# A change to a kernel

A Trainium2 kernel in raw Bass. Each change is traced through the code before it is run; then its result is given, and at the end why.

## The inputs

From the reference program:

~~~python
kernel_name = 'mk_seq_postln_d1_jaxref_r8_39c0b5'
~~~

The reference program's inputs, by name, type and shape:

~~~text
L0_attn_x: float32 [1, 2048, 128]
L0_attn_W_dq: float32 [64, 128]
L0_attn_W_uq: float32 [128, 64]
L0_attn_W_dkv: float32 [64, 128]
L0_attn_W_uk: float32 [128, 64]
L0_attn_W_uv: float32 [128, 64]
L0_attn_W_o: float32 [128, 128]
L0_ffn_w_router: float32 [128, 8]
L0_ffn_wi: float32 [8, 128, 512]
L0_ffn_wo: float32 [8, 512, 128]
~~~

## The kernel

This version passes the check below. Parts that the changes do not touch are left out, as marked.

~~~python
from contextlib import ExitStack
import numpy as np
import concourse.bass as bass
from concourse import mybir
P = 128
T, C = 2048, 128
HEADS, HD = 16, 8
LAT = 64
QUERIES = 512
SUPERS = T // QUERIES
TILES = T // P
QT = QUERIES // P
HG = 4
GROUPS = HEADS // HG
UNITS = SUPERS * GROUPS
PARTS = 3
COPIES = (PARTS + 2, PARTS)
SPLITS = 3
STORES = (2, 1)
MROW = 126
VC = HD + 1
PRING = 12
SRING = 3
AHEAD = 1
EARLY = 16
LEAD = 5
ITEM_WORK = 2400
RUSH, RUSH_WORK = 20, 3000
LAG = 2
BIG = -1e38
EXPERTS, FF, CAP = 8, 512, 80
MOE_GROUPS = 2
MT = TILES // MOE_GROUPS
SLOTS = EXPERTS * CAP
ZERO_ROW = SLOTS
TRASH = SLOTS + 1
IN_ROWS = TRASH + 2 * MT * P
FC = FF // P
ST = SLOTS // P
PIECE = 2
PIECES = MT // PIECE
BLENDED = 2
BT = BLENDED * PIECE
EPS = 1e-5
F32, BF16, U32 = mybir.dt.float32, mybir.dt.bfloat16, mybir.dt.uint32
ALU = mybir.AluOpType
ACT = mybir.ActivationFunctionType
AX = mybir.AxisListType
def super_of(u):
    return u // GROUPS
def unit_steps(u):
    return QT * (super_of(u) + 1)
STEPS = [(u, j) for u in range(UNITS) for j in range(unit_steps(u))]
FIRST = [sum(unit_steps(v) for v in range(u)) for u in range(UNITS + 1)]
NSTEP = len(STEPS)
def first_query(u, j):
    return P * max(0, j - QT * super_of(u))
def is_diagonal(u, j):
    return j >= QT * super_of(u)
def max_items(u):
    return [(qt, h, c) for qt in range(QT) for h in range(HG) for c in range(super_of(u) + 1)]
ITEMS_BEFORE = [0]
for _u in range(UNITS):
    ITEMS_BEFORE.append(ITEMS_BEFORE[-1] + len(max_items(_u)))
def max_step(u):
    return max(0, FIRST[u] - LEAD - 1)
def item_work(i):
    u, qt, _, c = ALL_ITEMS[i]
    return 60 + (QUERIES if c < super_of(u) else (qt + 1) * P)
# ... lines 70 to 83 left out
ALL_ITEMS = [(u, *it) for u in range(UNITS) for it in max_items(u)]
WOVEN = woven()
for _u in range(AHEAD + 2, UNITS):
    assert ITEMS_BEFORE[_u] not in sum(sum(WOVEN[:max_step(_u - 2) + 2], []), [])
WIDE = max_step(UNITS - 1) + 2
def score_bank(n):
    return n % SRING if n < HG * WIDE else n % (2 * SRING)
def used_before(n):
    return max((m for m in range(max(0, n - 4 * SRING), n) if score_bank(m) == score_bank(n)), default=None)
def schedule():
    out = []
    for u in range(AHEAD, UNITS):
        out.append((max_step(u), "max_rows", u))
        out.append((max_step(u) + 1, "max_turn", u))
    for u in range(UNITS):
        out.append((FIRST[u + 1] - 1 + LAG, "keep_y", u))
    for s in range(SUPERS):
        b = FIRST[GROUPS * (s + 1)] + 3
        for q in range(QT):
            out.append((b + q, "y_turn", QT * s + q))
        out += [(b + 4, "norm_ln", ("attn", s)), (b + 5, "norm_out", ("attn", s))]
        b += 2 * (s < SUPERS - 1)
        out += [(b + 6, "x1_turn", s), (b + 7, "logits", s)]
    for g in range(MOE_GROUPS):
        b = FIRST[2 * GROUPS * (g + 1)] + 3 + 8 + 2 * (g < MOE_GROUPS - 1)
        out += [(b, "top2", g), (b + 1, "count", g), (b + 1, "slots", g)]
        b += 13 if g < MOE_GROUPS - 1 else 2
        if g < MOE_GROUPS - 1:
            out += [(b, "in_turn", (g, 0)), (b + 1, "in_turn", (g, 1))]
            b += 1
        else:
            out += [(b, "one_hot", g), (b, "dispatch", (g, 0)), (b, "dispatch", (g, 1)), (b, "gated", g)]
        out.append((b + 1, "expert_h", (g, 0)))
        for e in range(EXPERTS):
            if e + 1 < EXPERTS:
                out.append((b + 3 + 2 * e, "expert_h", (g, e + 1)))
            out.append((b + 2 + 2 * e + (g == MOE_GROUPS - 1), "expert_o", (g, e)))
        b += 2 * EXPERTS + 2
        out.append((b, "send_back", g))
        if g == MOE_GROUPS - 1:
            out += [(b, "gated_turn", e) for e in range(EXPERTS)]
            out += [(b, "blend", PIECES * g + piece) for piece in range(BLENDED)]
        b = FIRST[UNITS - 1] + 1 if g < MOE_GROUPS - 1 else b + 1
        for piece in range(PIECES):
            k = PIECES * g + piece
            wait = 2 if g < MOE_GROUPS - 1 or piece == 0 else 4
            out += [(b, "combine", k), (b + 1, "norm_ln", ("moe", k)), (b + wait, "norm_out", ("moe", k))]
            b += 3
    return sorted(out, key=lambda x: x[0])
SCHEDULE = schedule()
LAST = max(x[0] for x in SCHEDULE)
TASKS = [[x[1:] for x in SCHEDULE if x[0] == b] for b in range(LAST + 1)]
ORDERED = [x for b in TASKS for x in b]
ITEMS_AFTER = [ITEMS_BEFORE[AHEAD] + EARLY + sum(len(gap) for row in WOVEN[:b + 1] for gap in row) for b in range(NSTEP)]
FILLED = ("max_rows", "y_turn", "norm_out", "logits", "top2", "combine")
CONSUMER = {"max_turn": "scalar", "y_turn": "vector", "x1_turn": "scalar", "logits": "vector", "count": "vector",
            "in_turn": "scalar", "dispatch": "scalar", "gated_turn": "scalar", "blend": "vector", "expert_h": "scalar", "expert_o": "vector"}
TURNS = [x for x in ORDERED if x[0] in CONSUMER]
TURN = {x: n for n, x in enumerate(TURNS)}
TAIL_TURN = sum(1 for b in TASKS[:NSTEP + LAG] for x in b if x[0] in CONSUMER)
TAIL_BANKS = (7, 0, 1, 2, 3, 4, 5)
def bank_of(n):
    return 7 if n < TAIL_TURN else TAIL_BANKS[(n - TAIL_TURN) % len(TAIL_BANKS)]
def emptied(n):
    return sum(1 for m in range(n + 1) if CONSUMER[TURNS[m][0]] == CONSUMER[TURNS[n][0]])
def inputs_from(g, e):
    name = "in_turn" if g < MOE_GROUPS - 1 else "dispatch"
    return TURN[(name, (g, ((e + 1) * CAP - 1) // QUERIES))]
def norm_count(key):
    return [x[1] for x in ORDERED if x[0] == "norm_ln"].index(key) + 1
def norm_slots(kind, k):
    return (0, QT) if kind == "attn" else (k % 2 * PIECE, k % 2 * PIECE + PIECE)
def program(nc, x_d, wdq_d, wuq_d, wdkv_d, wuk_d, wuv_d, wo_d, router_d, wi_d, wo2_d, out_d):
    ctx = ExitStack()
    with ctx:
        def sb(name, shape, dt=F32):
            return ctx.enter_context(nc.sbuf_tensor(name, shape, dt))
        def sem(name):
            return ctx.enter_context(nc.semaphore(name))
        parts_d = [nc.dram_tensor(f"parts_{n}", (COPIES[i], C, T), BF16, kind="Internal").ap() for i, n in enumerate("kq")]
        exp_in_d = nc.dram_tensor("exp_in", (IN_ROWS, C), F32, kind="Internal").ap()
        exp_out_d = [nc.dram_tensor(f"exp_out_{g}", (SLOTS + 1, C), F32, kind="Internal").ap() for g in range(MOE_GROUPS)]
# ... lines 166 to 170 left out
        x1 = sb("x1", [P, TILES, C])
        yT = [sb(f"yT{g}", [P, QUERIES]) for g in range(GROUPS)]
        wi = sb("wi", [P, EXPERTS, FF])
        wo2 = sb("wo2", [P, EXPERTS, FC, C])
# ... lines 175 to 181 left out
        after = kT[:, :, :].rearrange("p h t -> p (h t)")
        hot = [after[:, i * 2 * SLOTS:(i + 1) * 2 * SLOTS].bitcast(F32) for i in range(MT)]
        numbers = after[:, MT * 2 * SLOTS:(MT + 1) * 2 * SLOTS].bitcast(F32)
        first_hot, gated = [[after[:, i * 2 * SLOTS:(i + 1) * 2 * SLOTS].bitcast(F32) for i in range(n, n + BT)]
                            for n in (MT + 1, MT + 1 + BT)]
        dist = first_hot + gated
# ... lines 188 to 191 left out
        router = sb("router", [C, EXPERTS])
        small = wo2[:, :, :, :].rearrange("p e f c -> p (e f c)")[:, T:2 * T]
        def early(i, rows, cols):
            return small[0:rows, i * C:i * C + cols]
        wdq, wuq, wdkv, wuk = early(0, LAT, C), early(1, C, LAT), early(2, LAT, C), early(3, C, LAT)
        wuv, wo, wuqT, woT = early(4, C, LAT), early(5, C, C), early(6, LAT, C), early(7, C, C)
        uq_uk, keffT, veff = early(8, LAT, LAT), early(9, LAT, C), early(10, LAT, C)
        qw, kw, vw = early(11, C, C), early(12, C, C), early(13, C, C)
        ident = sb("ident", [P, P])
        ident16 = sb("ident16", [P, P], BF16)
        ones16 = sb("ones16", [P, P], BF16)
        tri16 = sb("tri16", [P, P], BF16)
        later16 = sb("later16", [P, P], BF16)
        causal = sb("causal", [P, QUERIES])
# ... lines 206 to 213 left out
        res = sb("res", [P, QT, C])
        stats = sb("stats", [P, QT, 6])
        mv = sb("mv", [P, QT, 2])
# ... lines 217 to 219 left out
        rs = sb("rs", [P, QT])
        nt = sb("nt", [P, QT])
        eps = sb("eps", [P, 1])
        half = sb("half", [P, 2 * MT])
        minus_mid = sb("minus_mid", [P, MT])
        radius = sb("radius", [P, MT])
        lg = sb("lg", [P, MT, EXPERTS])
        top = sb("top", [P, MT, 8])
# ... lines 228 to 230 left out
        lgm = sb("lgm", [P, MT, 8])
# ... lines 232 to 237 left out
        slot = sb("slot", [P, 2 * MT])
# ... lines 239 to 247 left out
        ring = ctx.enter_context(nc.psum_tensor("ring", [P, 2 * SRING, QUERIES], F32))
        scT = [ring[:, i, :] for i in range(SRING)]
        sc = [ring[:, SRING + i, :] for i in range(SRING)]
        acc = ctx.enter_context(nc.psum_tensor("acc", [P, QUERIES], F32))
        ms = ctx.enter_context(nc.psum_tensor("ms", [P, QUERIES], F32))
        BANKS = [*scT, *sc, acc[:, :], ms[:, :]]
        s_w = sem("s_w")
        s_router = sem("s_router")
        s_x = [sem(f"s_x{i}") for i in range(SUPERS)]
        s_ffw = sem("s_ffw")
        s_const = sem("s_const")
# ... lines 259 to 285 left out
        turn_made = sem("turn_made")
        empty = {"vector": sem("empty_v"), "scalar": sem("empty_s")}
        attn_kept = sem("attn_kept")
        summed = sem("summed")
        var_ready = sem("var_ready")
        rs_ready = sem("rs_ready")
        x1_done = sem("x1_done")
        lgm_done = sem("lgm_done")
# ... lines 294 to 297 left out
        scattered = sem("scattered")
        numbered = sem("numbered")
        centred = sem("centred")
        dist_made = sem("dist_made")
        hots_made = sem("hots_made")
        gated_made = sem("gated_made")
        ein_in = sem("ein_in")
# ... lines 305 to 307 left out
        out_ready = sem("out_ready")
        s_out = sem("s_out")
        chain = sem("chain")
        def turn_bank(task):
            return BANKS[bank_of(TURN[task])]
        def take_bank(eng, task):
            n = TURN[task]
            before = [m for m in range(n) if bank_of(m) == bank_of(n)]
            if before:
                eng.wait_ge(empty[CONSUMER[TURNS[before[-1]][0]]], emptied(before[-1]))
        def kq_banks(i):
            return (sc[0], sc[1]) if i % 2 == 0 else (acc, ms)
        def moe_rows(k):
            piece = k - PIECES * (MOE_GROUPS - 1)
            if 0 <= piece < BLENDED:
                return blended[:, piece * PIECE:(piece + 1) * PIECE, :]
            return x[:, k * PIECE:(k + 1) * PIECE, :]
        def token_rows(d, a, b):
            return d[a * P:b * P, :].rearrange("(n p) c -> p n c", p=P)
        block = ctx.enter_context(nc.Block())
        @block.sync
        def _(sp):
            for dst, src in ((wuq, wuq_d), (wuk, wuk_d), (wo, wo_d), (wdq, wdq_d), (wuv, wuv_d), (wdkv, wdkv_d)):
                sp.dma_start(dst, src).then_inc(s_w, 16)
            def clear_slots():
                sp.wait_ge(s_const, 3)
                sp.dma_start(exp_in_d[0:SLOTS, :].rearrange("(n p) c -> p n c", p=P),
                             causal[:, 0:C].unsqueeze(1).to_broadcast([P, ST, C])).then_inc(cleared, 16)
                for g in range(MOE_GROUPS):
                    sp.dma_start(exp_out_d[g][ZERO_ROW:ZERO_ROW + 1, :], causal[0:1, 0:C]).then_inc(cleared, 16)
            def store_parts(i, n):
                sp.wait_ge(kq_mid, 2 * i + n + 1)
                sp.wait_ge(kq_lo, 2 * i + n + 1)
                for first in range(0, COPIES[n], PARTS):
                    count = min(PARTS, COPIES[n] - first)
                    sp.dma_start(parts_d[n].rearrange("b c t -> c b t")[:, first:first + count, i * QUERIES:(i + 1) * QUERIES],
                                 split[2 * (i % SPLITS) + n][:, 0:count, :]).then_inc(parts_out[2 * (i % SPLITS) + n], 16)
            def load_products(n, a, b, done, heads=(0, HEADS)):
                lo, hi = heads
                rows = PARTS * HD
                all_rows = parts_d[n].rearrange("b (d h) t -> (b d) h t", h=HEADS)
                dst = kT[:, :, a * QUERIES:b * QUERIES] if n == 0 else qT[a % 2][:, :, :]
                for turn in range(PARTS):
                    first = turn * HD if n == 0 else 0
                    sp.dma_start(dst[turn * rows:(turn + 1) * rows, lo:hi, :],
                                 all_rows[first:first + rows, lo:hi, a * QUERIES:b * QUERIES]).then_inc(done, 16)
# ... lines 354 to 366 left out
            for n in range(2):
                sp.wait_ge(*((s_rows, 2) if n == 0 else (q_rows, 1)))
                sp.wait_ge(parts_out[2 + n], 16 * STORES[n])
                load_products(n, 1, 2, kq_in[1])
            sp.wait_ge(s_rows, SUPERS)
            for i in range(2, SUPERS):
                for n in range(2):
                    store_parts(i, n)
            clear_slots()
            for i in range(2, SUPERS):
                sp.wait_ge(parts_out[2 * (i % SPLITS)], 16 * STORES[0] * (i // SPLITS + 1))
                load_products(0, i, i + 1, kq_in[i])
            for b in range(LAST + 1):
                if b == FIRST[GROUPS]:
                    for i in range(SUPERS):
                        sp.wait_ge(parts_out[2 * (i % SPLITS) + 1], 16 * STORES[1] * (i // SPLITS + 1))
                    sp.wait_ge(v_made, SUPERS)
                    sp.dma_start(wi[:, :, :], wi_d.rearrange("e h f -> h e f")).then_inc(s_ffw, 16)
                    sp.dma_start(wo2[:, :, :, :], wo2_d.rearrange("e (f p) h -> p e f h", p=P)).then_inc(s_ffw, 16)
                for name, arg in TASKS[b]:
                    if name == "max_turn" and arg in (GROUPS + 1, 2 * GROUPS + 1):
                        s = super_of(arg) + 1
                        sp.wait_ge(scT_made, HG * FIRST[GROUPS * (s - 1)])
                        load_products(1, s, s + 1, kq_in[s])
                    if name == "expert_o" and arg[1] in (EXPERTS // 2 - 1, EXPERTS - 1):
                        g, e = arg
                        e0 = e + 1 - EXPERTS // 2
                        sp.wait_ge(o_kept, EXPERTS * g + e + 1)
                        sp.dma_start(exp_out_d[g][e0 * CAP:(e + 1) * CAP, :].rearrange("(e p) h -> p e h", p=CAP),
                                     x[0:CAP, g * MT + e0:g * MT + e + 1, :]).then_inc(o_out, 16)
                    if name == "slots" and arg < MOE_GROUPS - 1:
                        sp.wait_ge(scattered, 16 * 2 * MT)
                        sp.dma_start(ein, exp_in_d[0:SLOTS, :].rearrange("(n p) c -> p n c", p=P)).then_inc(ein_in, 16)
                    if name == "norm_out" and arg[0] == "moe":
# ... lines 401 to 425 left out
            def fill_k(i):
                rows = kT[P // 2:P, :, i * QUERIES:(i + 1) * QUERIES].bitcast(U32)
                nc.gpsimd.memset(rows, one_pair).then_inc(s_rows, 1)
# ... lines 429 to 440 left out
            def scatter(g):
                pool.wait_ge(slots_done, g + 1)
                pool.wait_ge(cleared, 16 * (1 + MOE_GROUPS))
                for n in range(2 * MT):
                    pool.indirect_dma_start(exp_in_d[:, :], bass.IndirectOffsetOnAxis(slot_in[:, n:n + 1], 0),
                                            x1[:, g * MT + n % MT, :], None).then_inc(scattered, 16)
            def gather(g):
                pool.wait_ge(o_out, 16 * 2 * (g + 1))
                if g:
                    pool.wait_ge(out_ready, PIECES * g)
                last = g == MOE_GROUPS - 1
                for i in range(BT if last else 0, MT):
                    for choice in range(2):
                        dst = back2[:, i, :] if choice else back2[:, i - BT, :] if last else x[:, g * MT + i, :]
                        n = choice * MT + i
                        pool.indirect_dma_start(dst, None, exp_out_d[g][:, :], bass.IndirectOffsetOnAxis(slot_out[:, n:n + 1], 0)
                                                ).then_inc(gathered[PIECES * g + i // PIECE], 16)
# ... lines 458 to 472 left out
        def _(act):
# ... lines 474 to 492 left out
            def keep_maxT(u, bank):
                if u >= 2:
                    act.wait_ge(max_in[u % 2], 16 * (u // 2))
                nc.scalar.activation(maxT[u % 2][:, :], bank.bitcast(BF16)[0:2 * HG * QT, 0:P], ACT.Copy).then_inc(maxT_kept, 1)
            def max_to_rows(u):
                act.wait_ge(maxT_kept, u + 1)
                g = u % GROUPS
                rows = qT[super_of(u) % 2][MROW:MROW + 2, g * HG:(g + 1) * HG, :]
                act.dma_start(rows.rearrange("a h (q t) -> a h q t", t=P), maxT[u % 2][:, :]).then_inc(max_in[u % 2], 16)
# ... lines 502 to 518 left out
            for b in range(LAST + 1):
                if b < NSTEP:
                    exps(b)
                for name, arg in TASKS[b]:
                    if name == "keep_y":
                        act.wait_ge(pv_done, FIRST[arg + 1])
                        if arg >= GROUPS:
                            act.wait_ge(turn_made, TURN[("y_turn", QT * super_of(arg) - 1)] + 1)
                        nc.scalar.activation(yT[arg % GROUPS][:, :], acc[:, :], ACT.Copy).then_inc(y_kept, 1)
                    if name == "max_turn":
                        act.wait_ge(turn_made, TURN[(name, arg)] + 1)
                        keep_maxT(arg, turn_bank((name, arg)))
                        max_to_rows(arg)
                        nc.scalar.sem_inc(empty["scalar"], 1)
                    if name == "norm_ln":
                        k = norm_count(arg)
                        lo, hi = norm_slots(*arg)
                        act.wait_ge(var_ready, k)
                        nc.scalar.activation(lnv[:, lo:hi], mv[:, lo:hi, 1], ACT.Ln, bias=eps[:, 0:1]).then_inc(rs_ready, 1)
                        act.wait_ge(rs_ready, 2 * k - 1)
                        nc.scalar.activation(rs0[:, lo:hi], lnv[:, lo:hi], ACT.Exp, scale=-0.5).then_inc(rs_ready, 1)
                    if name == "x1_turn":
                        act.wait_ge(turn_made, TURN[(name, arg)] + 1)
                        if arg:
                            last = ("expert_h", (arg // 2 - 1, EXPERTS - 1)) if arg % 2 == 0 else ("logits", arg - 1)
                            act.wait_ge(turn_made, TURN[last] + 1)
                        nc.scalar.activation(x1T, turn_bank((name, arg)), ACT.Copy).then_inc(empty["scalar"], 1)
                    if name == "top2":
                        act.wait_ge(lgm_done, arg + 1)
                        nc.scalar.activation(ex[:, :, :], lgm[:, :, :], ACT.Exp).then_inc(ex_done, 1)
                    if name == "in_turn":
                        act.wait_ge(turn_made, TURN[(name, arg)] + 1)
                        act.wait_ge(turn_made, TURN[("logits", 2 * arg[0] + 1)] + 1)
                        n = (QT, 1)[arg[1]] * P
                        nc.scalar.activation(einT[:, arg[1] * QUERIES:arg[1] * QUERIES + n], turn_bank((name, arg))[:, 0:n],
                                             ACT.Copy).then_inc(empty["scalar"], 1)
                    if name == "one_hot":
                        act.wait_ge(numbered, 1)
                        act.wait_ge(centred, 1)
                        for i in range(MT):
                            nc.scalar.activation(dist[i], numbers, ACT.Abs, bias=minus_mid[:, i:i + 1]).then_inc(dist_made, 1)
                    if name == "dispatch":
                        act.wait_ge(turn_made, TURN[(name, arg)] + 1)
                        lo = arg[1] * QUERIES
                        n = min(QUERIES, SLOTS - lo)
                        nc.scalar.activation(einT[:, lo:lo + n], turn_bank((name, arg))[:, 0:n], ACT.Copy).then_inc(empty["scalar"], 1)
                    if name == "gated_turn":
                        act.wait_ge(turn_made, TURN[(name, arg)] + 1)
                        nc.scalar.activation(gatedT[0:CAP, arg, :], turn_bank((name, arg))[0:CAP, 0:BT * P], ACT.Copy).then_inc(empty["scalar"], 1)
                    if name == "expert_h":
                        act.wait_ge(turn_made, TURN[(name, arg)] + 1)
                        if arg[0] * EXPERTS + arg[1] >= 2:
                            e = arg[0] * EXPERTS + arg[1] - 2
                            act.wait_ge(turn_made, TURN[("expert_o", (e // EXPERTS, e % EXPERTS))] + 1)
                        nc.scalar.activation(hT[arg[1] % 2][:, :, :], turn_bank((name, arg))[:, 0:FC * CAP].rearrange("p (f t) -> p f t", f=FC),
                                             ACT.Relu).then_inc(empty["scalar"], 1)
        @block.vector
        def _(dve):
# ... lines 577 to 579 left out
            def next_item():
                row_max(items[0])
                items[0] += 1
            def link(ins):
                made[0] += 1
                result = made[0]
                ins.then_inc(chain, 1)
                if may_fill[0] and items[0] < items[1]:
                    next_item()
                dve.wait_ge(chain, result)
# ... lines 590 to 592 left out
            def by_value(w):
                return w.rearrange("p (h d) -> p d h", d=HD)
# ... lines 595 to 605 left out
            def keep_xT(i):
                dve.wait_ge(xT_made, i + 1)
                nc.vector.tensor_copy(xT[:, i * QUERIES:(i + 1) * QUERIES], scT[i % 2][:, :]).then_inc(xT_kept, 1)
# ... lines 609 to 623 left out
            def row_max(i):
                u, qt, h, c = ALL_ITEMS[i]
                dve.wait_ge(sc_made, i + 1)
                dst = part_max[u % 2][:, qt * HG + h, c:c + 1]
                if c < super_of(u):
                    nc.vector.tensor_reduce(dst, sc[i % SRING][:, :], AX.X, ALU.max).then_inc(sc_used, 1)
                else:
                    w = (qt + 1) * P
                    if i >= 2:
                        dve.wait_ge(sc_used, i - 1)
                    nc.vector.tensor_tensor_reduce(unused[i % 2][:, 0:w], sc[i % SRING][:, 0:w], causal[:, QUERIES - w:QUERIES], 1.0, 3 * BIG,
                                                   ALU.add, ALU.max, dst).then_inc(sc_used, 1)
            def max_rows(u):
                dve.wait_ge(sc_used, ITEMS_BEFORE[u + 1])
                if u >= 2:
                    if u < 2 + AHEAD:
                        dve.wait_ge(w_made, 4 + u - 2)
                    else:
                        dve.wait_ge(turn_made, TURN[("max_turn", u - 2)] + 1)
                link(nc.vector.tensor_reduce(neg_max[:, :], part_max[u % 2][:, :, 0:super_of(u) + 1], AX.X, ALU.max, negate=True))
                m = max16[u % 2]
                nm = neg_max[:, :].rearrange("p (q h) -> p h q", q=QT)
                link(nc.vector.tensor_copy(m[:, 0, :, :], nm))
                nc.vector.tensor_tensor(m[:, 1, :, :], nm, m[:, 0, :, :], ALU.subtract).then_inc(max_done, 1)
            dve.wait_ge(s_const, 11)
            for u in range(AHEAD):
                for i in range(ITEMS_BEFORE[u], ITEMS_BEFORE[u + 1]):
                    row_max(i)
                max_rows(u)
            for _ in range(EARLY):
                next_item()
            def moments(rows, kind, k):
                lo, hi = norm_slots(kind, k)
                for q in range(lo, hi):
                    ins = nc.vector.bn_stats(stats[:, q, :], rows[:, q - lo, :])
                link(ins)
                for q in range(lo, hi):
                    ins = nc.vector.bn_aggr(mv[:, q, :], stats[:, q, :])
                ins.then_inc(var_ready, 1)
                dve.wait_ge(var_ready, norm_count((kind, k)))
                link(nc.vector.tensor_scalar(var[:, lo:hi], mv[:, lo:hi, 1], EPS, None, ALU.add))
            def y_turn(tile):
                s, q = divmod(tile, QT)
                bank = turn_bank(("y_turn", tile)).rearrange("p (h e) -> p h e", h=HEADS)
                dve.wait_ge(turn_made, TURN[("y_turn", tile)] + 1)
# ... lines 669 to 671 left out
                nc.vector.tensor_tensor(r.rearrange("p (h d) -> p h d", h=HEADS), bank[:, :, 0:HD],
                                        recip[:, :, :].to_broadcast([P, HEADS, HD]), ALU.mult).then_inc(chain, 1)
                dve.wait_ge(chain, made[0])
                nc.vector.sem_inc(empty["vector"], 1)
                if q == QT - 1:
                    nc.vector.sem_inc(attn_kept, 1)
            def norm_out(kind, k):
                n = norm_count((kind, k))
                lo, hi = norm_slots(kind, k)
                tiles = hi - lo
                root, h, step = rs[:, lo:hi], rs0[:, lo:hi], nt[:, lo:hi]
                dve.wait_ge(rs_ready, 2 * n)
                link(nc.vector.scalar_tensor_tensor(step, h, -0.5, h, ALU.mult, ALU.mult))
                link(nc.vector.tensor_tensor(step, step, var[:, lo:hi], ALU.mult))
                link(nc.vector.scalar_tensor_tensor(root, step, 1.5, h, ALU.add, ALU.mult))
                if (kind, k) == ("attn", 0):
                    for n in range(2):
                        dve.wait_ge(parts_out[2 * (SPLITS - 1) + n], 16 * STORES[n])
                for q in range(tiles):
                    if kind == "attn":
                        src, dst = res[:, q, :], x1[:, k * QT + q, :]
                    else:
                        src = dst = moe_rows(k)[:, q, :]
                    ins = nc.vector.tensor_scalar(dst, src, mv[:, lo + q, 0:1], rs[:, lo + q:lo + q + 1], ALU.subtract, ALU.mult)
                    if q == tiles - 1:
                        ins.then_inc(x1_done if kind == "attn" else out_ready, 1)
            def highest(s):
                tiles = range((s % 2) * QT, (s % 2 + 1) * QT)
                for i in tiles:
                    ins = nc.vector.max(top[:, i, :], lg[:, i, :])
                link(ins)
                for i in tiles:
                    ins = nc.vector.max_index(top_i[:, i, :], top[:, i, :], lg[:, i, :])
                link(ins)
            def top2(g):
                if g:
                    for piece in range(PIECES):
                        dve.wait_ge(gathered[PIECES * (g - 1) + piece], 16 * 2 * PIECE)
                link(nc.vector.tensor_copy(expert[:, :, :], top_i[:, :, 0:2].rearrange("p i k -> p k i")))
                nc.vector.tensor_tensor(mask16[:, :, :], iota_e[:, :].unsqueeze(1).to_broadcast([P, 2 * MT, EXPERTS]),
                                        expert[:, :, :].rearrange("p k i -> p (k i)").unsqueeze(2).to_broadcast([P, 2 * MT, EXPERTS]),
                                        ALU.is_equal).then_inc(mask_done, 1)
                nc.vector.tensor_tensor(lgm[:, :, :], top[:, :, :], top[:, :, 0:1].to_broadcast([P, MT, 8]),
                                        ALU.subtract).then_inc(lgm_done, 1)
                link(nc.vector.memset(exs[:, :], 0.0))
                dve.wait_ge(ex_done, g + 1)
                link(nc.vector.tensor_reduce(exs[:, :], ex[:, :, :], AX.X, ALU.add))
                link(nc.vector.reciprocal(exr[:, :], exs[:, :]))
                nc.vector.tensor_tensor(gate[:, :, :], ex[:, :, 0:2].rearrange("p i k -> p k i"),
                                        exr[:, :].unsqueeze(1).to_broadcast([P, 2, MT]), ALU.mult).then_inc(chain, 1)
                made[0] += 1
            def slots(g):
                dve.wait_ge(turn_made, TURN[("count", g)] + 1)
                counts = turn_bank(("count", g))[:, 0:2 * MT * EXPERTS].rearrange("p (n e) -> p n e", e=EXPERTS)
                made[0] += 1
                nc.vector.tensor_tensor(cw[:, :, :], counts, mask16[:, :, :], ALU.mult).then_inc(chain, 1)
                dve.wait_ge(chain, made[0])
                nc.vector.sem_inc(empty["vector"], 1)
                link(nc.vector.tensor_reduce(place[:, :], cw[:, :, :], AX.X, ALU.add))
                nc.vector.scalar_tensor_tensor(slot[:, :], expert[:, :, :].rearrange("p k i -> p (k i)"), float(CAP), place[:, :],
                                               ALU.mult, ALU.add)
                if g < MOE_GROUPS - 1:
                    link(nc.vector.tensor_scalar(over[:, :], place[:, :], float(CAP), None, ALU.is_gt))
                    link(nc.vector.tensor_tensor(away[:, :], trash1[:, :], slot[:, :], ALU.subtract))
                    link(nc.vector.tensor_tensor(away[:, :], away[:, :], over[:, :], ALU.mult))
                else:
                    link(nc.vector.tensor_scalar(away[:, :], place[:, :], float(CAP), float(SLOTS), ALU.is_gt, ALU.mult))
                link(nc.vector.tensor_tensor(slot[:, :], slot[:, :], away[:, :], ALU.add))
                if g == MOE_GROUPS - 1:
                    link(nc.vector.tensor_scalar(half[:, :], slot[:, :], 0.5, None, ALU.mult))
                    nc.vector.scalar_tensor_tensor(minus_mid[:, :], half[:, 0:MT], -1.0, half[:, MT:2 * MT], ALU.mult, ALU.subtract).then_inc(centred, 1)
                    link(nc.vector.tensor_tensor(radius[:, :], half[:, 0:MT], half[:, MT:2 * MT], ALU.subtract))
                    link(nc.vector.scalar_tensor_tensor(radius[:, :], radius[:, :], -1.0, radius[:, :], ALU.mult, ALU.max))
                nc.vector.tensor_scalar(slot_out[:, :], slot[:, :], float(ZERO_ROW + 1), -1.0, ALU.min, ALU.add)
                if g < MOE_GROUPS - 1:
                    nc.vector.tensor_scalar(slot_in[:, :], slot[:, :], -1.0, None, ALU.add).then_inc(slots_done, 1)
            def combine(k):
                g, piece = divmod(k, PIECES)
                last, tiles = g == MOE_GROUPS - 1, range(piece * PIECE, (piece + 1) * PIECE)
                if last and piece < BLENDED:
                    dve.wait_ge(turn_made, TURN[("blend", k)] + 1)
                    made[0] += 1
                    nc.vector.tensor_tensor(moe_rows(k), turn_bank(("blend", k))[:, 0:PIECE * C].rearrange("p (n c) -> p n c", c=C),
                                            x1[:, k * PIECE:(k + 1) * PIECE, :], ALU.add).then_inc(chain, 1)
                    dve.wait_ge(chain, made[0])
                    nc.vector.sem_inc(empty["vector"], 1)
# ... lines 758 to 769 left out
            def one_hot(g):
                for i in range(MT):
                    dve.wait_ge(dist_made, i + 1)
                    nc.vector.tensor_scalar(hot[i], dist[i], radius[:, i:i + 1], None, ALU.is_equal).then_inc(hots_made, 1)
            def gated_hot(g):
                dve.wait_ge(hots_made, MT)
                for i in range(BT):
                    link(nc.vector.tensor_scalar(first_hot[i], numbers, slot[:, i:i + 1], None, ALU.is_equal))
                    link(nc.vector.tensor_scalar(gated[i], numbers, slot[:, MT + i:MT + i + 1], gate[:, 1, i:i + 1],
                                                 ALU.is_equal, ALU.mult))
                    nc.vector.scalar_tensor_tensor(gated[i], first_hot[i], gate[:, 0, i:i + 1], gated[i],
                                                   ALU.mult, ALU.add).then_inc(gated_made, 1)
            for b in range(LAST + 1):
# ... lines 783 to 785 left out
                for name, arg in TASKS[b]:
# ... lines 787 to 791 left out
                    if name == "norm_ln":
                        kind, k = arg
                        if kind == "attn":
                            if k < SUPERS - 1:
                                dve.wait_ge(summed, k + 1)
                            else:
                                link(nc.vector.tensor_tensor(res[:, :, :], res[:, :, :], x[:, k * QT:(k + 1) * QT, :], ALU.add))
                            moments(res[:, :, :], "attn", k)
                    if name == "norm_out":
                        norm_out(*arg)
                    if name == "logits":
                        dve.wait_ge(turn_made, TURN[(name, arg)] + 1)
                        nc.vector.tensor_copy(lg[:, (arg % 2) * QT:(arg % 2 + 1) * QT, :],
                                              turn_bank((name, arg))[:, 0:QT * EXPERTS].rearrange("p (q e) -> p q e", e=EXPERTS)
                                              ).then_inc(empty["vector"], 1)
                        dve.wait_ge(empty["vector"], emptied(TURN[(name, arg)]))
                        highest(arg)
                    if name == "top2":
                        top2(arg)
                    if name == "slots":
                        slots(arg)
                    if name == "expert_o":
                        g, e = arg
                        dve.wait_ge(turn_made, TURN[(name, arg)] + 1)
                        nc.vector.tensor_copy(x[0:CAP, g * MT + e, :], turn_bank((name, arg))[0:CAP, 0:C]).then_inc(o_kept, 1)
                        dve.wait_ge(o_kept, EXPERTS * g + e + 1)
                        nc.vector.sem_inc(empty["vector"], 1)
# ... lines 819 to 825 left out
        def _(pe):
# ... lines 827 to 831 left out
            def turn_x(i):
                pe.wait_ge(s_x[i], 16)
                if i >= 2:
                    pe.wait_ge(xT_kept, i - 1)
                for q in range(QT):
                    ins = nc.tensor.transpose(scT[i % 2][:, q * P:(q + 1) * P], x[:, i * QT + q, :], ident[:, :])
                ins.then_inc(xT_made, 1)
# ... lines 839 to 863 left out
            def scores_for_max(i):
                u, qt, h, c = ALL_ITEMS[i]
                s, head = super_of(u), u % GROUPS * HG + h
                if i == ITEMS_BEFORE[u] and s == 0:
                    pe.wait_ge(kq_first[u], 16 * 2 * PARTS)
                if i == ITEMS_BEFORE[u] and s and u == s * GROUPS:
                    pe.wait_ge(kq_in[s], 16 * 2 * PARTS)
                if i >= SRING:
                    pe.wait_ge(sc_used, i - SRING + 1)
                w = QUERIES if c < s else (qt + 1) * P
                nc.tensor.matmul(sc[i % SRING][:, 0:w], qT[s % 2][0:MROW, head, qt * P:(qt + 1) * P],
                                 kT[0:MROW, head, c * QUERIES:c * QUERIES + w], start=True, stop=True).then_inc(sc_made, 1)
            def turn_max(u, bank):
                pe.wait_ge(max_done, u + 1)
                return nc.tensor.transpose(bank.bitcast(BF16)[0:2 * HG * QT, 0:P],
                                           max16[u % 2][:, :, :, :].rearrange("p a h q -> p (a h q)"), ident16[:, :])
# ... lines 880 to 895 left out
            def attn_v(b):
                u, j = STEPS[b]
                off = first_query(u, j)
                pe.wait_ge(exp_done, HG * (b + 1))
                if j == 0 and u:
                    pe.wait_ge(y_kept, u)
                for h in range(HG):
                    head = u % GROUPS * HG + h
                    ins = nc.tensor.matmul(acc[32 * h:32 * h + VC, off:QUERIES], v[:, j, head, :],
                                           probs[:, (HG * b + h) % PRING, 0:QUERIES - off],
                                           start=(j == 0), stop=(j == unit_steps(u) - 1), skip_group_check=True)
                ins.then_inc(pv_done, 1)
            pe.wait_ge(kq_r1, 2 * SUPERS - 2)
            pe.wait_ge(s_const, 9)
            for u in range(AHEAD):
# ... lines 911 to 914 left out
                else:
                    pe.wait_ge(kq_r1, 2 * SUPERS)
                turn_max(u, ms[:, :]).then_inc(w_made, 1)
            for i in range(ITEMS_BEFORE[AHEAD], ITEMS_BEFORE[AHEAD] + EARLY):
                scores_for_max(i)
            pe.wait_ge(v_kept, SUPERS)
            pe.wait_ge(s_const_v, 2)
            pe.wait_ge(maxT_kept, AHEAD)
            def task(name, arg):
                t = (name, arg)
                if name not in CONSUMER:
                    return
                take_bank(pe, t)
                bank = turn_bank(t)
# ... lines 929 to 932 left out
                    pe.wait_ge(y_kept, GROUPS * (s + 1))
                    for g in range(GROUPS):
                        ins = nc.tensor.transpose(bank[:, g * P:(g + 1) * P], yT[g][:, q * P:(q + 1) * P], ident[:, :])
                if name == "x1_turn":
                    pe.wait_ge(x1_done, arg + 1)
                    for q in range(QT):
                        ins = nc.tensor.transpose(bank[:, q * P:(q + 1) * P], x1[:, arg * QT + q, :], ident[:, :])
                if name == "logits":
                    pe.wait_ge(empty["scalar"], emptied(TURN[("x1_turn", arg)]))
                    pe.wait_ge(s_router, 16)
                    for q in range(QT):
                        ins = nc.tensor.matmul(bank[:, q * EXPERTS:(q + 1) * EXPERTS], x1T[:, q * P:(q + 1) * P], router[:, :],
                                               start=True, stop=True)
# ... lines 946 to 958 left out
                if name == "dispatch":
                    g, part = arg
                    n = min(QUERIES, SLOTS - part * QUERIES)
                    for i in range(MT):
                        pe.wait_ge(hots_made, i + 1)
                        ins = nc.tensor.matmul(bank[:, 0:n], x1[:, g * MT + i, :], hot[i][:, part * QUERIES:part * QUERIES + n],
                                               start=(i == 0), stop=(i == MT - 1))
# ... lines 966 to 969 left out
                if name == "blend":
                    g, piece = divmod(arg, PIECES)
                    pe.wait_ge(empty["scalar"], emptied(TURN[("gated_turn", EXPERTS - 1)]))
                    pe.wait_ge(o_kept, EXPERTS * (g + 1))
                    for i in range(PIECE):
# ... lines 975 to 1005 left out
                    pe.wait_ge(exp_done, HG * NSTEP)
                for t in TASKS[b]:
                    task(*t)
NAMES = ["L0_attn_x", "L0_attn_W_dq", "L0_attn_W_uq", "L0_attn_W_dkv", "L0_attn_W_uk", "L0_attn_W_uv", "L0_attn_W_o",
         "L0_ffn_w_router", "L0_ffn_wi", "L0_ffn_wo"]
def kernel(**inputs):
    import concourse.bacc as bacc
    from concourse.bass_utils import run_bass_kernel_spmd
    nc = bacc.Bacc("TRN2", target_bir_lowering=False, num_devices=1)
    arrays, args = {}, []
    for name in NAMES:
        a = np.ascontiguousarray(inputs[name])
        if name == "L0_attn_x":
            a = a.reshape(T, C)
        arrays[f"in_{name}"] = a
        args.append(nc.dram_tensor(f"in_{name}", a.shape, mybir.dt.from_np(a.dtype), kind="ExternalInput").ap())
    out = nc.dram_tensor("out_y", (T, C), F32, kind="ExternalOutput").ap()
    program(nc, *args, out)
    r = run_bass_kernel_spmd(nc, [arrays], core_ids=[0])
    return np.asarray(r.results[0]["out_y"]).reshape(1, T, C)
~~~

## The check

Each version is built for the chip and then run in the instruction-level simulator with its race detector on. The run must end, and the outputs must be finite and agree with the reference within bounds. A version can fail by a data race, a semaphore race, a deadlock, NaN or inf, wrong values, a read of memory that it has not written, or a refusal by the build. The simulator fills memory that was never written with NaN and refuses most reads of bytes that still belong to an earlier tile. The race detector takes semaphore waits and drains, with what follows from them, as order. Queue order serves between TensorE's matmuls and transposes, except in the row-tile case below; on another engine it does not order a compute instruction's write after an earlier compute instruction's read, whatever the distance. It also counts as data races, when nothing orders them, two engines on one PSUM bank and 32-partition quadrant, reads included; two matmuls from different row tiles of one tiling mode into one bank and quadrant; and two Pool instructions in which different Q7 cores both read or both write the same 16 partitions, the cores being counted from each operand's start partition. A wait on an engine's compute instruction covers its earlier compute instructions. Most reads of SBUF or PSUM bytes last written under another tensor's name are refused, padding included.

## Change 1, to the kernel above

~~~diff
--- before.py
+++ after.py
@@ -91,7 +91,7 @@
 def used_before(n):
     return max((m for m in range(max(0, n - 4 * SRING), n) if score_bank(m) == score_bank(n)), default=None)
 def schedule():
-    out = []
+    out = [(1, "centre", 0)]
     for u in range(AHEAD, UNITS):
         out.append((max_step(u), "max_rows", u))
         out.append((max_step(u) + 1, "max_turn", u))
@@ -136,7 +136,7 @@
 ORDERED = [x for b in TASKS for x in b]
 ITEMS_AFTER = [ITEMS_BEFORE[AHEAD] + EARLY + sum(len(gap) for row in WOVEN[:b + 1] for gap in row) for b in range(NSTEP)]
 FILLED = ("max_rows", "y_turn", "norm_out", "logits", "top2", "combine")
-CONSUMER = {"max_turn": "scalar", "y_turn": "vector", "x1_turn": "scalar", "logits": "vector", "count": "vector",
+CONSUMER = {"centre": "vector", "max_turn": "scalar", "y_turn": "vector", "x1_turn": "scalar", "logits": "vector", "count": "vector",
             "in_turn": "scalar", "dispatch": "scalar", "gated_turn": "scalar", "blend": "vector", "expert_h": "scalar", "expert_o": "vector"}
 TURNS = [x for x in ORDERED if x[0] in CONSUMER]
 TURN = {x: n for n, x in enumerate(TURNS)}
@@ -197,6 +197,7 @@
         wuv, wo, wuqT, woT = early(4, C, LAT), early(5, C, C), early(6, LAT, C), early(7, C, C)
         uq_uk, keffT, veff = early(8, LAT, LAT), early(9, LAT, C), early(10, LAT, C)
         qw, kw, vw = early(11, C, C), early(12, C, C), early(13, C, C)
+        off_mean = early(14, C, C)
         ident = sb("ident", [P, P])
         ident16 = sb("ident16", [P, P], BF16)
         ones16 = sb("ones16", [P, P], BF16)
@@ -220,8 +221,9 @@
         rs = sb("rs", [P, QT])
         nt = sb("nt", [P, QT])
         eps = sb("eps", [P, 1])
-        half = sb("half", [P, 2 * MT])
-        minus_mid = sb("minus_mid", [P, MT])
+        minus_sum = sb("minus_sum", [P, MT])
+        minus_mean = sb("minus_mean", [P, QT])
+        token_rs = sb("token_rs", [P, MT])
         radius = sb("radius", [P, MT])
         lg = sb("lg", [P, MT, EXPERTS])
         top = sb("top", [P, MT, 8])
@@ -298,6 +300,9 @@
         scattered = sem("scattered")
         numbered = sem("numbered")
         centred = sem("centred")
+        off_mean_made = sem("off_mean_made")
+        router_centred = sem("router_centred")
+        shifts = sem("shifts")
         dist_made = sem("dist_made")
         hots_made = sem("hots_made")
         gated_made = sem("gated_made")
@@ -381,6 +386,7 @@
                     for i in range(SUPERS):
                         sp.wait_ge(parts_out[2 * (i % SPLITS) + 1], 16 * STORES[1] * (i // SPLITS + 1))
                     sp.wait_ge(v_made, SUPERS)
+                    sp.wait_ge(router_centred, 1)
                     sp.dma_start(wi[:, :, :], wi_d.rearrange("e h f -> h e f")).then_inc(s_ffw, 16)
                     sp.dma_start(wo2[:, :, :, :], wo2_d.rearrange("e (f p) h -> p e f h", p=P)).then_inc(s_ffw, 16)
                 for name, arg in TASKS[b]:
@@ -537,6 +543,14 @@
                         nc.scalar.activation(lnv[:, lo:hi], mv[:, lo:hi, 1], ACT.Ln, bias=eps[:, 0:1]).then_inc(rs_ready, 1)
                         act.wait_ge(rs_ready, 2 * k - 1)
                         nc.scalar.activation(rs0[:, lo:hi], lnv[:, lo:hi], ACT.Exp, scale=-0.5).then_inc(rs_ready, 1)
+                    if name == "norm_out" and arg[0] == "moe" and arg[1] >= PIECES * (MOE_GROUPS - 1):
+                        k = arg[1]
+                        lo, hi = norm_slots(*arg)
+                        act.wait_ge(shifts, k - PIECES * (MOE_GROUPS - 1) + 1)
+                        for q in range(PIECE):
+                            row = moe_rows(k)[:, q, :]
+                            ins = nc.scalar.activation(row, row, ACT.Identity, scale=rs[:, lo + q:lo + q + 1], bias=minus_mean[:, lo + q:lo + q + 1])
+                        ins.then_inc(out_ready, 1)
                     if name == "x1_turn":
                         act.wait_ge(turn_made, TURN[(name, arg)] + 1)
                         if arg:
@@ -556,7 +570,7 @@
                         act.wait_ge(numbered, 1)
                         act.wait_ge(centred, 1)
                         for i in range(MT):
-                            nc.scalar.activation(dist[i], numbers, ACT.Abs, bias=minus_mid[:, i:i + 1]).then_inc(dist_made, 1)
+                            nc.scalar.activation(dist[i], numbers, ACT.Abs, scale=2.0, bias=minus_sum[:, i:i + 1]).then_inc(dist_made, 1)
                     if name == "dispatch":
                         act.wait_ge(turn_made, TURN[(name, arg)] + 1)
                         lo = arg[1] * QUERIES
@@ -646,6 +660,7 @@
                 link(nc.vector.tensor_copy(m[:, 0, :, :], nm))
                 nc.vector.tensor_tensor(m[:, 1, :, :], nm, m[:, 0, :, :], ALU.subtract).then_inc(max_done, 1)
             dve.wait_ge(s_const, 11)
+            nc.vector.tensor_scalar(off_mean, ident[:, :], -1.0 / C, None, ALU.add).then_inc(off_mean_made, 1)
             for u in range(AHEAD):
                 for i in range(ITEMS_BEFORE[u], ITEMS_BEFORE[u + 1]):
                     row_max(i)
@@ -680,6 +695,8 @@
                 lo, hi = norm_slots(kind, k)
                 tiles = hi - lo
                 root, h, step = rs[:, lo:hi], rs0[:, lo:hi], nt[:, lo:hi]
+                if kind == "attn":
+                    root = token_rs[:, k % 2 * QT:k % 2 * QT + QT]
                 dve.wait_ge(rs_ready, 2 * n)
                 link(nc.vector.scalar_tensor_tensor(step, h, -0.5, h, ALU.mult, ALU.mult))
                 link(nc.vector.tensor_tensor(step, step, var[:, lo:hi], ALU.mult))
@@ -687,12 +704,15 @@
                 if (kind, k) == ("attn", 0):
                     for n in range(2):
                         dve.wait_ge(parts_out[2 * (SPLITS - 1) + n], 16 * STORES[n])
+                if kind == "moe" and k >= PIECES * (MOE_GROUPS - 1):
+                    nc.vector.scalar_tensor_tensor(minus_mean[:, lo:hi], mv[:, lo:hi, 0], -1.0, root, ALU.mult, ALU.mult).then_inc(shifts, 1)
+                    return
                 for q in range(tiles):
                     if kind == "attn":
                         src, dst = res[:, q, :], x1[:, k * QT + q, :]
                     else:
                         src = dst = moe_rows(k)[:, q, :]
-                    ins = nc.vector.tensor_scalar(dst, src, mv[:, lo + q, 0:1], rs[:, lo + q:lo + q + 1], ALU.subtract, ALU.mult)
+                    ins = nc.vector.tensor_scalar(dst, src, mv[:, lo + q, 0:1], root[:, q:q + 1], ALU.subtract, ALU.mult)
                     if q == tiles - 1:
                         ins.then_inc(x1_done if kind == "attn" else out_ready, 1)
             def highest(s):
@@ -711,8 +731,10 @@
                 nc.vector.tensor_tensor(mask16[:, :, :], iota_e[:, :].unsqueeze(1).to_broadcast([P, 2 * MT, EXPERTS]),
                                         expert[:, :, :].rearrange("p k i -> p (k i)").unsqueeze(2).to_broadcast([P, 2 * MT, EXPERTS]),
                                         ALU.is_equal).then_inc(mask_done, 1)
-                nc.vector.tensor_tensor(lgm[:, :, :], top[:, :, :], top[:, :, 0:1].to_broadcast([P, MT, 8]),
-                                        ALU.subtract).then_inc(lgm_done, 1)
+                link(nc.vector.tensor_tensor(lgm[:, :, :], top[:, :, :], top[:, :, 0:1].to_broadcast([P, MT, 8]), ALU.subtract))
+                nc.vector.tensor_tensor(lgm[:, :, :], lgm[:, :, :], token_rs[:, :].unsqueeze(2).to_broadcast([P, MT, 8]),
+                                        ALU.mult).then_inc(lgm_done, 1)
+            def gates(g):
                 link(nc.vector.memset(exs[:, :], 0.0))
                 dve.wait_ge(ex_done, g + 1)
                 link(nc.vector.tensor_reduce(exs[:, :], ex[:, :, :], AX.X, ALU.add))
@@ -738,9 +760,8 @@
                     link(nc.vector.tensor_scalar(away[:, :], place[:, :], float(CAP), float(SLOTS), ALU.is_gt, ALU.mult))
                 link(nc.vector.tensor_tensor(slot[:, :], slot[:, :], away[:, :], ALU.add))
                 if g == MOE_GROUPS - 1:
-                    link(nc.vector.tensor_scalar(half[:, :], slot[:, :], 0.5, None, ALU.mult))
-                    nc.vector.scalar_tensor_tensor(minus_mid[:, :], half[:, 0:MT], -1.0, half[:, MT:2 * MT], ALU.mult, ALU.subtract).then_inc(centred, 1)
-                    link(nc.vector.tensor_tensor(radius[:, :], half[:, 0:MT], half[:, MT:2 * MT], ALU.subtract))
+                    nc.vector.scalar_tensor_tensor(minus_sum[:, :], slot[:, 0:MT], -1.0, slot[:, MT:2 * MT], ALU.mult, ALU.subtract).then_inc(centred, 1)
+                    link(nc.vector.tensor_tensor(radius[:, :], slot[:, 0:MT], slot[:, MT:2 * MT], ALU.subtract))
                     link(nc.vector.scalar_tensor_tensor(radius[:, :], radius[:, :], -1.0, radius[:, :], ALU.mult, ALU.max))
                 nc.vector.tensor_scalar(slot_out[:, :], slot[:, :], float(ZERO_ROW + 1), -1.0, ALU.min, ALU.add)
                 if g < MOE_GROUPS - 1:
@@ -795,7 +816,8 @@
                             if k < SUPERS - 1:
                                 dve.wait_ge(summed, k + 1)
                             else:
-                                link(nc.vector.tensor_tensor(res[:, :, :], res[:, :, :], x[:, k * QT:(k + 1) * QT, :], ALU.add))
+                                nc.vector.tensor_tensor(res[:, :, :], res[:, :, :], x[:, k * QT:(k + 1) * QT, :], ALU.add).then_inc(summed, 1)
+                                dve.wait_ge(summed, SUPERS)
                             moments(res[:, :, :], "attn", k)
                     if name == "norm_out":
                         norm_out(*arg)
@@ -810,6 +832,12 @@
                         top2(arg)
                     if name == "slots":
                         slots(arg)
+                        gates(arg)
+                    if name == "centre":
+                        dve.wait_ge(turn_made, TURN[(name, arg)] + 1)
+                        nc.vector.tensor_copy(router[:, :], turn_bank((name, arg))[:, 0:EXPERTS]).then_inc(router_centred, 1)
+                        dve.wait_ge(router_centred, 1)
+                        nc.vector.sem_inc(empty["vector"], 1)
                     if name == "expert_o":
                         g, e = arg
                         dve.wait_ge(turn_made, TURN[(name, arg)] + 1)
@@ -920,8 +948,13 @@
             pe.wait_ge(v_kept, SUPERS)
             pe.wait_ge(s_const_v, 2)
             pe.wait_ge(maxT_kept, AHEAD)
+            def keep_busy(n):
+                for _ in range(n):
+                    nc.tensor.matmul(acc[:, :], ident[:, :], causal[:, :], start=True, stop=True, skip_group_check=True)
             def task(name, arg):
                 t = (name, arg)
+                if t == ("x1_turn", SUPERS - 1):
+                    keep_busy(2)
                 if name not in CONSUMER:
                     return
                 take_bank(pe, t)
@@ -933,13 +966,17 @@
                     pe.wait_ge(y_kept, GROUPS * (s + 1))
                     for g in range(GROUPS):
                         ins = nc.tensor.transpose(bank[:, g * P:(g + 1) * P], yT[g][:, q * P:(q + 1) * P], ident[:, :])
+                if name == "centre":
+                    pe.wait_ge(s_router, 16)
+                    pe.wait_ge(off_mean_made, 1)
+                    ins = nc.tensor.matmul(bank[:, 0:EXPERTS], off_mean, router[:, :], start=True, stop=True)
                 if name == "x1_turn":
-                    pe.wait_ge(x1_done, arg + 1)
+                    pe.wait_ge(summed, arg + 1)
                     for q in range(QT):
-                        ins = nc.tensor.transpose(bank[:, q * P:(q + 1) * P], x1[:, arg * QT + q, :], ident[:, :])
+                        ins = nc.tensor.transpose(bank[:, q * P:(q + 1) * P], res[:, q, :], ident[:, :])
                 if name == "logits":
                     pe.wait_ge(empty["scalar"], emptied(TURN[("x1_turn", arg)]))
-                    pe.wait_ge(s_router, 16)
+                    pe.wait_ge(router_centred, 1)
                     for q in range(QT):
                         ins = nc.tensor.matmul(bank[:, q * EXPERTS:(q + 1) * EXPERTS], x1T[:, q * P:(q + 1) * P], router[:, :],
                                                start=True, stop=True)
@@ -959,6 +996,7 @@
                 if name == "dispatch":
                     g, part = arg
                     n = min(QUERIES, SLOTS - part * QUERIES)
+                    pe.wait_ge(x1_done, SUPERS)
                     for i in range(MT):
                         pe.wait_ge(hots_made, i + 1)
                         ins = nc.tensor.matmul(bank[:, 0:n], x1[:, g * MT + i, :], hot[i][:, part * QUERIES:part * QUERIES + n],
@@ -1006,6 +1044,10 @@
                     pe.wait_ge(exp_done, HG * NSTEP)
                 for t in TASKS[b]:
                     task(*t)
+                    if t == ("logits", SUPERS - 1):
+                        keep_busy(2)
+                    if t == ("count", MOE_GROUPS - 1):
+                        keep_busy(3)
 NAMES = ["L0_attn_x", "L0_attn_W_dq", "L0_attn_W_uq", "L0_attn_W_dkv", "L0_attn_W_uk", "L0_attn_W_uv", "L0_attn_W_o",
          "L0_ffn_w_router", "L0_ffn_wi", "L0_ffn_wo"]
 def kernel(**inputs):
~~~

### Trace

1. The hunks in order.
- `schedule` starts with `(1, "centre", 0)`, and `CONSUMER` gains `"centre": "vector"`. This touches turn numbers and banks.
- `off_mean = early(14, C, C)` is a view in `wo2`.
- `half` and `minus_mid` go; `minus_sum`, `minus_mean` and `token_rs` come. Three semaphores are added.
- SP waits for `router_centred` before the `wi` and `wo2` loads.
- ACT takes the final scaling of moe pieces 4 to 7. `one_hot` uses `scale=2.0` and `minus_sum`.
- DVE writes `off_mean`. Attention norms put their root in `token_rs`. Moe norms with k >= 4 write `minus_mean` and return.
- `top2` scales `lgm`; `gates` is split off and runs after `slots`.
- `slots` drops the halving. The last residual add increments `summed`.
- DVE gains the `centre` task, and PE gains the `centre` matmul.
- `x1_turn` reads `res` after `summed`, `logits` waits for `router_centred`, and `dispatch` waits for `x1_done`.
- `keep_busy` writes `acc` before the last `x1_turn`, after the last `logits` and after the last `count`.

2. Turn numbering. FIRST = 0, 4, 8, 12, 16, ...; max_step(1) = max(0, 4-6) = 0, so `max_turn` 1 is at b = 1. The sort is stable and centre comes first, so centre is turn 0 and `max_turn` 1 is turn 1, both on bank 7 (`ms`). Is `ms` free for turn 0? `turn_max(0, ms)` is read by ACT, and PE passes `pe.wait_ge(maxT_kept, AHEAD)` first. Turn 1 waits on `empty["vector"]` >= emptied(0) = 1. DVE raises that by `sem_inc` after `dve.wait_ge(router_centred, 1)`, so the copy has finished. Later counts come from `TURNS` and shift together. Since b = 1 is below NSTEP, `TAIL_TURN` shifts too.

3. Can centre deadlock? PE needs `s_router` and `off_mean_made`; DVE makes the latter before any item. DVE waits for turn 0 only in its own b = 1, which is the pattern `slots` and `expert_o` also follow during attention. The weave lines and the router load are left out, so whether that load is early cannot be read; it has no visible dependence on a later task. SP's wait sits at b = 16, after centre.

4. Who owns the `off_mean` bytes? `small` has 2048 columns, which is 16 places of 128. Visible entries use 0 to 13, and 14 covers 1792 to 1919. DVE writes it after `dve.wait_ge(s_const, 11)`, PE waits for `off_mean_made`, and the `wo2` DMA waits for `router_centred`, which follows the matmul through `turn_made`. The view is under the name `wo2`, so no name changes. The router overwrite follows its load and the PE read by the same chain. The matmul has K = 128 and 8 fp32 columns, which fits one bank.

5. Mathematics of centring. `off_mean` is I - 1/C, symmetric, so the product is the router minus its column mean. Then res·router_centred = (res - mean)·router. Dividing by the deviation is a positive factor per token, so `max` and `max_index` keep their order. `lgm` is multiplied by `token_rs` before Exp. Super k writes columns (k%2)*4 to +4, the same index as `top`. The write is linked before `top2` reads. Super 2 overwrites them only after `top2(0)`, and the chain waits in between order that write after the read.

6. `res` now has a PE reader. Does anything write it too soon? The next super's y_turn is a later turn, and DVE waits for `turn_made` of that turn before writing, which covers the earlier transposes. Pool's add follows `attn_kept`, hence the same wait. The DVE reads in `norm_out` used to be ordered through `x1_done`; the linked waits in `highest`, reached before the next y_turn, cover them now.

7. `summed` has two producers. Supers 0 to 2 come from lines left out, and the last from DVE. DVE passed `summed` >= 3 at k = 2 before making its increment, so no wait for 3 can be met by it. PE's wait for 4 needs all four. The last add follows y_turn's `dve.wait_ge(chain, made[0])`, and `moments` follows `summed` >= SUPERS.

8. Lost `x1_done` at `x1_turn`: who reads x1? `dispatch` now waits for `x1_done` >= 4. `scatter` waits for `slots_done`, a later DVE instruction. The blended combine waits for a turn after `dispatch`. `x1T` for super 0 is no longer held behind the `parts_out` wait in `norm_out` through `x1_done`. Its allocation is left out; if it overlaid a split buffer, that order would have to come another way. The printed lines do not show such an overlay.

9. `gates` after `slots`. ACT's Exp waits for `lgm_done`, made after a linked subtract and the multiply. `gates` waits for `ex_done`, and that also protects `lgm` for the second group. `gate` ends with a chain increment and `made[0] += 1`. In `gated_hot` the first link waits for a larger count before `gate` is read. `slots` itself never reads `gate`.

10. `one_hot`. For slots a, b the distance is |2n - (a+b)| and the radius |a-b|. Take a = 5, b = 100: n = 5 gives 95 and n = 100 gives 95. An overflowing b gains 640, so its root lies beyond the numbers. All are small integers, exact in fp32. `slot` is linked before both readers, and ACT waits for `centred`.

11. Final scaling on ACT. Row*rs + (-mean*rs) is the same norm, and the [P,1] scale and bias are legal for ScalarE. ACT waits for `shifts` 1, 2, 3, 4 for k = 4 to 7; those increments follow the linked root and every DVE read of the rows. Can rs or `minus_mean` be overwritten early? With base B, norm_out is at B+2, B+7, B+10, B+13 and norm_ln at B+1, B+4, B+7, B+10. Piece 2 reuses piece 0's slots after `rs_ready` from ACT's norm_ln at B+7, behind ACT's norm_out at B+2. Piece 3 depends on B+10, behind B+7. At equal B+7 the stable sort puts norm_out of piece 1 first on both engines, so no cycle forms.

12. `out_ready` now rises on two engines. DVE gives 1 to 4 and ACT 5 to 8. ACT's first increment follows `shifts`, a DVE instruction issued after those four, and a wait on it covers them. No wait for 4 or less can be met by ACT.

13. `keep_busy` writes `acc`, bank 6. `TAIL_BANKS` = (7,0,1,2,3,4,5) omits 6. ACT's last read of `acc` is keep_y of unit 15. The super 3 y_turns made PE wait for `y_kept` >= 16 before the last `x1_turn`. The accesses after that are TensorE only and use all rows. `causal` holds 0 and -1e38, so the identity product stays finite. Nothing reads it. Whether another view reuses `causal` is not printed.

14. Semaphores rise by three. SBUF goes from 96 to 80 bytes per partition for the exchanged names.

15. Weighing. Every printed change closes. The riskiest new access is PE's read of `res`; y_turn's `dve.wait_ge(turn_made, TURN[("y_turn", tile)] + 1)` closes it against the next write. What remains is a hidden overlay of `x1T`, `causal` or place 14, and the hidden router load. A pass is the forecast, with a data race as the next possibility.

Verdict before the run: it passes the check (chance of passing: 82 in 100).

### Result

The version passed the check. It also gave the right result on a Trainium2 chip.

## Why change 1 passed

A near version failed with a data race:

~~~text
RaceCondition: Single-core race (core 0)
WRITE(wo2) without proper synchronization with prior op WRITE(wo2) which is DVE instruction #33, but this WRITE is only synchronized with DVE instructions through #31. The current op is SDMA packets on HWDGE queue of SP (qSPDynamicHW) engines 0,1,2,3,4,5,6,7,8,9,10,11,12,13,14,15 (#58 on engine 0).
[cut]
~~~

From that version to this one:

~~~diff
--- before.py
+++ after.py
@@ -387,4 +387,5 @@
                         sp.wait_ge(parts_out[2 * (i % SPLITS) + 1], 16 * STORES[1] * (i // SPLITS + 1))
                     sp.wait_ge(v_made, SUPERS)
+                    sp.wait_ge(router_centred, 1)
                     sp.dma_start(wi[:, :, :], wi_d.rearrange("e h f -> h e f")).then_inc(s_ffw, 16)
                     sp.dma_start(wo2[:, :, :, :], wo2_d.rearrange("e (f p) h -> p e f h", p=P)).then_inc(s_ffw, 16)
~~~

The easiest place to break is `off_mean = early(14, C, C)`: it is a new tenant of `small`, the upper half of `wo2`, which SP later overwrites with `wo2_d`. DVE writes it after `dve.wait_ge(s_const, 11)`, later than the weight products that share `small`. The SP waits on `parts_out` and `v_made` do not cover that write.

`sp.wait_ge(router_centred, 1)` does. PE multiplies only after `pe.wait_ge(off_mean_made, 1)`. DVE copies the product only after `turn_made`, and that copy raises `router_centred`. So the DMA follows both the write of `off_mean` and TensorE's read of it.

The near version differs by this one line. Its message reports an SP DMA `WRITE(wo2)` against a DVE `WRITE(wo2)`, #33, while SP is synchronized with DVE only through #31. #33 is likely the `tensor_scalar` into `off_mean`. The message does not name the pair with PE's read, though the same line orders that too.

The deciding rule comes from the check: semaphore waits and drains, with what follows from them, are order. Reaching `b == FIRST[GROUPS]` in SP's program orders nothing against DVE. The chip run confirms the right result for the passing version; the near version on a chip is not run.

The trace in hindsight. The forecast was right. Step 4 decided it: it names the `off_mean` bytes in `wo2`, and closes them with the wait on `router_centred` and the chain through `turn_made`. Step 15 ranked the read of `res` as riskiest, but the near run broke at step 4's place.



Steps 3, 8 and 13 left the router load, the home of `x1T` and any other view of `causal` to unprinted lines, and step 7 took the first three `summed` increments from them. Step 4 checked only the visible places of `small`. The pass shows no fault from these in the simulator, and the chip gave the right result.

To carry over. When a new temporary is placed in bytes that a later DMA will overwrite, check that the DMA's issuing engine waits on a semaphore raised after both the temporary's write and its last read; waits that served the older tenants need not reach the new one.
